# A change to a kernel

A Trainium2 kernel in raw Bass. Each change is traced through the code before it is run; then its result is given, and at the end why.

## The inputs

From the reference program:

~~~python
kernel_name = 'mk_gnn_preln_d2_gnn_r8_db41d7'
~~~

The reference program's inputs, by name, type and shape:

~~~text
x: float32 [6250, 256]
src: int32 [100000]
dst: int32 [100000]
edge_type_16: int32 [100000]
L0_gnn_Wf: float32 [16, 256, 256]
L0_gnn_Wb: float32 [16, 256, 256]
L0_gnn_loop_weight: float32 [256, 256]
L0_gnn_forward_bias: float32 [256]
L0_gnn_backward_bias: float32 [256]
L0_gnn_self_bias: float32 [256]
L1_gnn_W: float32 [256, 256]
L1_gnn_att_src: float32 [8, 32]
L1_gnn_att_dst: float32 [8, 32]
L1_gnn_bias: float32 [256]
~~~

## The kernel

This version passes the check below. Parts that the changes do not touch are left out, as marked.

~~~python
from contextlib import ExitStack
import concourse.bass as bass
from concourse import mybir
F32 = mybir.dt.float32
F16 = mybir.dt.float16
BF16 = mybir.dt.bfloat16
I16 = mybir.dt.int16
I32 = mybir.dt.int32
ALU = mybir.AluOpType
ACT = mybir.ActivationFunctionType
AX = mybir.AxisListType
P = 128
# ... lines 13 to 16 left out
class Link:
    def __init__(self, eng, sem):
        self.eng, self.sem, self.base, self.k = eng, sem, 0, 0
    def loop(self, i, per):
        self.start, self.per = self.base + self.k, per
        self.base = self.start + i * per
        self.k = 0
    def end_loop(self, n):
        assert self.k == self.per, (self.k, self.per)
        self.base, self.k = self.start + n * self.per, 0
    def __call__(self, ins, wait=True):
        ins.then_inc(self.sem, 1)
        self.k += 1
        if wait:
            self.eng.wait_ge(self.sem, self.base + self.k)
def build(nc, x, src, dst, typ, wf, wb, wloop, bf, bb, bself, w1, att_src, att_dst, b1, out):
    N, D = x.shape
    H, F_HEAD = att_src.shape
    R = wf.shape[0]
    E = src.shape[0]
    NB = -(-N // P)
    HALF = 8
# ... lines 39 to 44 stand in the diff
    TQ = T // 16
    IT2 = T // 16
    ARENA = 85120 // 4
    WREG = max(R * 2 * D, NB * D, 2 * T * H)
    SB = 7
    assert NB % SB == 0
    OB = 8
    OG = (NB - 1) // OB
    FULL = E // P
    REST = E - FULL * P
    with ExitStack() as ctx:
        def sb(name, shape, dt):
            return ctx.enter_context(nc.sbuf_tensor(name, shape, dt))
        def sem(name):
            return ctx.enter_context(nc.semaphore(name))
        bank = [ctx.enter_context(nc.psum_tensor(f"bank{i}", [P, 512], F32)) for i in range(8)]
        iota_row = sb("iota_row", [P, T], F16)
        iota_part = sb("iota_part", [P, 1], F32)
        ident16 = sb("ident16", [P, P], F16)
        ident32 = sb("ident32", [P, P], F32)
# ... lines 65 to 70 stand in the diff
            size = {F32: 4, I32: 4, F16: 2, BF16: 2}[dt]
            n = 1
            for d in shape:
                n *= d
            words = -(-n * size // 4)
            assert at % 4 == 0 and at // 4 + words <= ARENA, (at, words)
            v = arena[:, at // 4:at // 4 + words]
            if dt != F32:
                v = v.bitcast(dt)
            v = v[:, 0:n]
            if len(shape) == 2:
                v = v.rearrange("p (a b) -> p a b", b=shape[1])
            if len(shape) == 3:
                v = v.rearrange("p (a b c) -> p a b c", b=shape[1], c=shape[2])
            return v, at + 4 * words
        col, at = carve(0, [3, TG * P], I32)
        sort_at = at
# ... lines 88 to 95 stand in the diff
        oloc, at = carve(at, [STEP, P], F16)
        oblk, at = carve(at, [STEP, NB], F16)
        olocT16, at = carve(at, [STEP, P], F16)
        olocT32, at = carve(at, [STEP, P], F32)
        oblkT_all, at = carve(at, [STEP, P], F16)
        oblkT = oblkT_all[0:64]
# ... lines 102 to 113 stand in the diff
        ckb, at = carve(at, [T], F32)
        sort_end = at
        accf, at = carve(0, [NB * (D + H)], F32)
        rows, at = carve(at, [16, D + H], F32)
        acc0 = accf[:, 0:NB * D]
        oh, at = carve(at, [16, P], F32)
        ohT, at = carve(at, [16, P], F32)
        segmax, at1 = carve(0, [TQ * P], F32)
        locT, at1 = carve(at1, [TQ * P], F16)
# ... lines 123 to 127 left out
        wrel = wreg[:, 0:R * 2 * D].rearrange("p (r c o) -> p r c o", c=2, o=D)
# ... lines 129 to 134 left out
        sblk = [sb(f"sblk{s}", [P, T], I16) for s in range(2)]
        deg = [sb(f"deg{s}", [P, NB], F32) for s in range(2)]
        inv = [sb(f"inv{s}", [P, NB], F32) for s in range(2)]
# ... lines 138 to 144 left out
        minus1 = sb("minus1", [P, 1], F32)
        xin = sb("xin", [P, D], F32)
        xh = sb("xh", [P, D], F32)
        hT = sb("hT", [P, 2, P], F32)
        stage = sb("stage", [P, 2, 4 * D], F32)
# ... lines 150 to 173 left out
        hTd = scratch("hTd", (NB * P, 2 * P))
# ... lines 175 to 184 left out
        dv = sem("dv")
        a_oh = sem("a_oh")
        a_used = sem("a_used")
# ... lines 188 to 190 left out
        s_oh = sem("s_oh")
        s_tr = sem("s_tr")
        s_trcopied = sem("s_trcopied")
        s_c = sem("s_c")
        s_h = sem("s_h")
        s_g = sem("s_g")
        s_eq = sem("s_eq")
        s_rk = sem("s_rk")
        s_pos = sem("s_pos")
        p_oh = sem("p_oh")
# ... lines 201 to 206 left out
        w_in = sem("w_in")
        wb_in = sem("wb_in")
# ... lines 209 to 218 left out
        hT_in = sem("hT_in")
        loop_psum = sem("loop_psum")
        self_ready = sem("self_ready")
        self_out = sem("self_out")
# ... lines 223 to 229 stand in the diff
        oh_ready = sem("oh_ready")
        agg_done = sem("agg_done")
        acc_free = sem("acc_free")
# ... lines 233 to 270 left out
        pace = sem("pace")
# ... lines 272 to 274 left out
        w_all = sem("w_all")
# ... lines 276 to 280 left out
        gathered = [sem(f"gathered{u}") for u in range(16)]
        stage_sem = [[sem(f"table_out{s}_{j}") for j in range(2)] for s in range(2)]
# ... lines 283 to 289 left out
        def _(sp):
# ... lines 291 to 310 left out
            sp.dma_start(wrel, wf.rearrange("r (c i) o -> i r c o", i=P)).then_inc(w_in, 16)
            def table_rows(s, it):
                rows_of = table[s].rearrange("(n r) d -> n (r d)", r=R)
                for j in range(4):
                    sp.wait_ge(rel_copied, 8 * (s * NB + it) + 2 * (j + 1))
                    sp.dma_start(rows_of[bass.ds(it * P, P), j * 4 * D:(j + 1) * 4 * D], stage[:, j % 2, :]).then_inc(stage_sem[s][j % 2], 16)
            with sp.Fori(0, NB) as it:
                sp.wait_ge(xin_used, it + 1)
                sp.dma_start(xin[:, :], xpad[bass.ds(it * P, P), :]).then_inc(xin_in, 16)
                sp.wait_ge(hT_ready, it + 1)
                sp.dma_start(hTd[bass.ds(it * P, P), :], hT[:, :, :].rearrange("p c n -> p (c n)")).then_inc(hT_out, 16)
# ... lines 322 to 337 stand in the diff
                sp.wait_ge(n_grow, it + 1)
                sp.dma_start(gtab[bass.ds(it * P, P), :], grow[:, 0:D + H]).then_inc(n_out, 16)
                sp.dma_start(stab[bass.ds(it * P, P), :], grow[:, D:D + H]).then_inc(n_out, 16)
# ... lines 341 to 350 left out
        def _(pool):
            link = Link(pool, consts)
            pool.iota(iota_row[:, :], pattern=[[1, T]], base=0, channel_multiplier=0, allow_small_or_imprecise_dtypes=True).then_inc(consts, 1)
            pool.iota(iota_part[:, :], pattern=[[0, 1]], base=0, channel_multiplier=1, allow_small_or_imprecise_dtypes=True).then_inc(consts, 1)
            link.base = 2
            link(pool.memset(ident16[:, :], 0.0))
            link(pool.affine_select(out=ident16[:, :], in_=ident16[:, :], compare_op=ALU.not_equal, fill=1.0, base=0, pattern=[[-1, P]], channel_multiplier=1))
# ... lines 358 to 368 stand in the diff
                    for h in range(2):
                        half = 2 * (k * IT2 + it) + h
                        pool.wait_ge(free, half + 1)
                        pool.sem_inc(pace, 1)
                        pool.tensor_copy(idxst[:, h, :], idx[:, bass.ds(it * 16 + h * HALF, HALF)]).then_inc(idx_copied, 1)
                        pool.wait_ge(idx_copied, half + 1)
                        pool.sem_inc(pace, 1)
# ... lines 376 to 381 stand in the diff
                    pool.wait_ge(stage_sem[s][q], 16 * (2 * NB + 1))
                gather(s, table[s], lambda u: rows[:, u, 0:D], sidx[s], rows_free)
            pool.wait_ge(n_out, 32 * NB + 32)
            pool.wait_ge(idx_ready, 1)
# ... lines 386 to 392 stand in the diff
                act.wait_ge(col_psum, n + 1)
                nc.scalar.copy(col[:, n // TG, (n % TG) * P:(n % TG + 1) * P], bank[n % 2][:, 0:P]).then_inc(col_taken, 1)
            act.wait_ge(var_ready, 1)
            nc.scalar.activation(rstd[:, :], mv[:, :, 1], ACT.Sqrt, bias=eps[:, 0:1]).then_inc(std_ready, 1)
            act.wait_ge(consts, NCONST)
            act.sem_inc(hT_out, 16)
# ... lines 399 to 432 stand in the diff
            with act.Fori(0, NB) as it:
                act.wait_ge(n_T, it + 1)
                nc.scalar.activation(hT[:, :, :], bank[0][:, 0:2 * P].rearrange("p (c n) -> p c n", n=P), ACT.Relu).then_inc(n_hT, 1)
                act.wait_ge(n_out, 32 * (it + 1))
                act.sem_inc(pace, 1)
                act.wait_ge(n_psum, it + 1)
                nc.scalar.copy(grow[:, :], bank[1][:, 0:D + 2 * H]).then_inc(n_grow, 1)
            with act.Fori(0, IT2) as it:
                for h in range(2):
                    for u in range(h * HALF, (h + 1) * HALF):
                        act.wait_ge(gathered[u], 16 * (2 * IT2 + it + 1))
# ... lines 444 to 459 left out
            with act.Fori(0, IT2) as it:
# ... lines 461 to 466 left out
                for h in range(2):
                    for u in range(h * HALF, (h + 1) * HALF):
                        act.wait_ge(gathered[u], 16 * (3 * IT2 + it + 1))
                    act.sem_inc(pace, 1)
                    nc.scalar.copy(rows[:, h * HALF:(h + 1) * HALF, D:D + H], score[:, h * HALF:(h + 1) * HALF, :]).then_inc(weights_in, 1)
        @block.tensor
        def _(pe):
            pe.wait_ge(consts, NCONST)
            pe.wait_ge(nat_ready, 1)
            for n in range(NG):
                if n >= 2:
# ... lines 478 to 483 stand in the diff
                if s:
                    pe.wait_ge(p_taken, s)
                nc.tensor.matmul(bank[6][:, 0:NB], zero16[:, 0:P], zero16[:, 0:NB], start=True, stop=False)
# ... lines 487 to 493 stand in the diff
                nc.tensor.matmul(bank[6][:, 0:NB], zero16[:, 0:P], zero16[:, 0:NB], start=False, stop=True).then_inc(a_done, 1)
# ... lines 495 to 563 stand in the diff
                        mm.then_inc(p_used, 1)
                for c in range(2):
# ... lines 566 to 584 stand in the diff
                    mm = nc.tensor.transpose(bank[0][:, c * P:(c + 1) * P], xh[:, c * P:(c + 1) * P], ident32[:, :])
                mm.then_inc(n_T, 1)
                pe.wait_ge(n_hT, it + 1)
                pe.wait_ge(n_used, it + 1)
                for c in range(2):
                    mm = nc.tensor.matmul(bank[1][:, 0:D + 2 * H], hT[:, c, :], w1x[:, c, :], start=(c == 0), stop=(c == 1))
                mm.then_inc(n_psum, 1)
            pe.wait_ge(gm_T, 1)
            nc.tensor.transpose(bank[2][0:H, 0:P], gmd[:, :], ident32[:, :]).then_inc(gm_mm, 1)
# ... lines 594 to 596 left out
            with pe.Fori(0, TQ) as q:
                pe.wait_ge(f_stage, q + 1)
                for j in range(2):
                    mm = nc.tensor.transpose(bank[0][:, j * P:(j + 1) * P], stg[:, j, :], ident32[:, :])
# ... lines 601 to 604 left out
            with pe.Fori(0, IT2) as it:
                for h in range(2):
                    pe.wait_ge(oh_ready, 16 * (2 * IT2 + it) + HALF * (h + 1))
                    for u in range(HALF):
                        mm = nc.tensor.matmul(bank[2 + h][:, u * H:(u + 1) * H], oh[:, h * HALF + u, :],
# ... lines 610 to 612 left out
            with pe.Fori(0, IT2) as it:
                for q in range(4):
# ... lines 615 to 617 left out
                    for u in range(4):
                        mm = nc.tensor.transpose(bank[q % 2][:, u * P:(u + 1) * P], oh[:, 4 * q + u, :], ident32[:, :])
                    mm.then_inc(l_T, 1)
                pe.wait_ge(l_ohT, 4 * it + 4)
                for u in range(16):
                    if u % HALF == 0:
                        blks = load_blocks(mybir.EngineType.PE, 0, it * 16 + u)
                    blk = blks[u % HALF]
                    mm = nc.tensor.matmul(bank[2][:, u * 2 * H:(u + 1) * 2 * H], ohT[:, u, :],
                                          tab2[:, bass.ds(blk * 2 * H, 2 * H)], start=True, stop=True)
                mm.then_inc(l_look, 1)
                for h in range(2):
# ... lines 630 to 636 stand in the diff
        @block.vector
        def _(dve):
            V = nc.vector
            link = Link(dve, dv)
            V.memset(nat[:, 1:3, :, :], 0).then_inc(dv, 1)
            link.base = 1
# ... lines 643 to 665 left out
            dve.wait_ge(w_all, 16 * 8)
            for c in range(2):
                for j in range(2):
                    link(V.tensor_tensor(xh[:, :], w1x[:, c, 0:D], att_rows[:, j, :], ALU.mult))
                    link(V.tensor_reduce(w1x[:, c, D + j * H:D + (j + 1) * H], xh[:, :].rearrange("p (h f) -> p h f", h=H), AX.X, ALU.add))
            dve.sem_inc(xin_used, 1)
            dve.sem_inc(self_out, 16)
            dve.wait_ge(consts, NCONST)
# ... lines 674 to 708 stand in the diff
                dve.wait_ge(b_tot, 2 * (s + 1))
                link(V.tensor_scalar(toti[:, :], bank[7][:, 0:NB], 127.0, None, ALU.add))
                link(V.tensor_scalar(toti[:, :], toti[:, :], 7, None, ALU.arith_shift_right))
                link(V.tensor_copy(tot[:, :], toti[:, :]))
# ... lines 713 to 743 stand in the diff
                            dve.sem_inc(xin_used, 1)
                            dve.wait_ge(loop_psum, it + 1)
                            V.scalar_tensor_tensor(selfst[:, :], bank[7][:, 0:D], 2.0, selfst[:, :], ALU.mult, ALU.add).then_inc(self_ready, 1)
                link.end_loop(ITS)
# ... lines 748 to 768 stand in the diff
                    link(V.tensor_scalar(sloc[s][:, cs], bank[c][:, 0:TH], -1.0, None, ALU.add))
                    link(V.tensor_copy(ckb[:, cs], bank[2 + c][:, 0:TH]))
                    link(V.scalar_tensor_tensor(sidx[s][:, cs], bank[4 + c][:, 0:TH], 1024.0, ckb[:, cs], ALU.mult, ALU.add))
                dve.sem_inc(p_taken, 1)
            for s in range(2):
                link(V.tensor_scalar(has[s][:, :], deg[s][:, :], 0.0, None, ALU.is_gt), wait=False)
                link(V.tensor_scalar(inv[s][:, :], deg[s][:, :], 1.0, None, ALU.max))
# ... lines 776 to 782 stand in the diff
            def blocks_of(s, t):
                return load_blocks(mybir.EngineType.DVE, s, t)
            dve.wait_ge(acc_in, 16)
            for s in range(2):
                with dve.Fori(0, IT2) as it:
                    for h in range(2):
                        dve.wait_ge(rows_free, 2 * (s * IT2 + it) + h + 1)
                        dve.sem_inc(pace, 1)
                        blks = blocks_of(s, it * 16 + h * HALF)
                        one_hots_ready(s, it, h)
                        for u in range(h * HALF, (h + 1) * HALF):
                            blk = blks[u % HALF]
# ... lines 795 to 803 stand in the diff
                for s in range(2):
                    a = acc0[:, bass.ds(b * D, D)]
                    link(V.scalar_tensor_tensor(a, bias_rows[:, 1 + s, :], has[s][:, bass.ds(b, 1)], a, ALU.mult, ALU.add))
            link.end_loop(NB)
# ... lines 808 to 877 left out
            with dve.Fori(0, IT2) as it:
# ... lines 879 to 889 left out
                def message(u):
                    dve.wait_ge(gathered[u], 16 * (3 * IT2 + it + 1))
                    r = rows[:, u, 0:D].rearrange("p (h f) -> p h f", h=H)
                    V.tensor_tensor(r, r, score[:, u, :].unsqueeze(2).to_broadcast([P, H, F_HEAD]), ALU.mult).then_inc(msg_ready, 1)
                def add(u, blk):
# ... lines 895 to 901 stand in the diff
                    for u in range(h * HALF, (h + 1) * HALF):
                        message(u)
                        if u % HALF >= 2:
                            add(u - 2, blks[u % HALF - 2])
# ... lines 906 to 912 stand in the diff
            link(V.reciprocal(rden[:, :, :], rden[:, :, :]))
            dve.wait_ge(x1_in, 16)
            groups = [(g * OB, OB) for g in range(OG)] + [(NB - 1, 1)]
            for b0, n in groups:
                for b in range(b0, b0 + n):
                    r = af[:, b, 0:D].rearrange("p (h f) -> p h f", h=H)
                    link(V.tensor_tensor(r, r, rden[:, b, :].unsqueeze(2).to_broadcast([P, H, F_HEAD]), ALU.mult), wait=False)
                    link(V.tensor_tensor(x_all[:, b, :], x_all[:, b, :], bias_rows[:, 3, :], ALU.add))
# ... lines 921 to 938 left out
~~~

## The check

Each version is built for the chip and then run in the instruction-level simulator with its race detector on. The run must end, and the outputs must be finite and agree with the reference within bounds. A version can fail by a data race, a semaphore race, a deadlock, NaN or inf, wrong values, a read of memory that it has not written, or a refusal by the build. The simulator fills memory that was never written with NaN and refuses most reads of bytes that still belong to an earlier tile.

## Change 1, to the kernel above

~~~diff
--- before.py
+++ after.py
@@ -39,6 +39,8 @@
     STEP = 2 * HALF
     ET = -(-E // (P * STEP)) * STEP
     ITS = ET // STEP
+    EC = ET + STEP
+    STEPS = 2 * ITS + 2
     TG = -(-ET // P)
     T = -(-(E // P + NB) // 16) * 16
     TH = T // 2
@@ -65,6 +67,7 @@
         before16 = sb("before16", [P, P], F16)
         above32 = sb("above32", [P, P], F32)
         ones32 = sb("ones32", [P, P], F32)
+        ones16 = sb("ones16", [P, P], F16)
         zero16 = sb("zero16", [P, 512], F16)
         arena = sb("arena", [P, ARENA], F32)
         def carve(at, shape, dt):
@@ -88,8 +91,8 @@
         nat, at = carve(at, [3, TG, P], I32)
         natf, at = carve(at, [3, TG, P], F32)
         at = sort_at
-        keyloc, at = carve(at, [ET], F32)
-        keyblk, at = carve(at, [ET], F32)
+        keyloc, at = carve(at, [EC], F32)
+        keyblk, at = carve(at, [EC], F32)
         pay, at = carve(at, [3, ET], F32)
         tmpi, at = carve(at, [2, ET], I32)
         posf, at = carve(at, [ET], F32)
@@ -102,12 +105,13 @@
         hist, at = carve(at, [STEP, NB], F32)
         gsel, at = carve(at, [HALF, NB], F32)
         gs, at = carve(at, [HALF], F32)
-        rk, at = carve(at, [STEP], F32)
-        junk, at = carve(at, [P], F16)
+        equal, at = carve(at, [HALF, P], F16)
+        blkT, at = carve(at, [T], F16)
         cnt, at = carve(at, [NB], F32)
         tot, at = carve(at, [NB], F32)
         toti, at = carve(at, [NB], I32)
         tend, at = carve(at, [NB], F32)
+        tendT, at = carve(at, [1], F32)
         ohi, at = carve(at, [4, T], F16)
         olo, at = carve(at, [4, 3 * P], F16)
         olo = olo.rearrange("p a (k e) -> p a k e", e=P)
@@ -223,7 +227,13 @@
         self_stored = sem("self_stored")
         rel_psum = sem("rel_psum")
         rel_copied = sem("rel_copied")
-        node_mm_done = sem("node_mm_done")
+        tend_ready = sem("tend_ready")
+        tend_psum = sem("tend_psum")
+        tend_cmp = sem("tend_cmp")
+        blk_psum = sem("blk_psum")
+        blk_taken = sem("blk_taken")
+        s_wide = sem("s_wide")
+        s_rank = sem("s_rank")
         acc_in = sem("acc_in")
         idx_copied = sem("idx_copied")
         rows_free = sem("rows_free")
@@ -322,16 +332,16 @@
                 sp.wait_ge(self_ready, it + 1)
                 sp.dma_start(xself[bass.ds(it * P, P), :], selfst[:, :]).then_inc(self_out, 16)
                 table_rows(0, it)
-            sp.wait_ge(node_mm_done, NB)
+            sp.wait_ge(rel_psum, 8 * NB)
             sp.dma_start(wrel, wb.rearrange("r (c i) o -> i r c o", i=P)).then_inc(wb_in, 16)
             sp.wait_ge(hT_out, 16 * (NB + 1))
-            with sp.Fori(0, NB) as it:
-                sp.wait_ge(node_mm_done, NB + it)
-                sp.dma_start(hT[:, :, :].rearrange("p c n -> p (c n)"), hTd[bass.ds(it * P, P), :]).then_inc(hT_in, 16)
-                table_rows(1, it)
             sp.wait_ge(p_taken, 2)
             sp.wait_ge(self_out, 16 * (NB + 1))
             sp.dma_start(acc0.rearrange("p (b d) -> p b d", d=D), xself.rearrange("(b p) d -> p b d", p=P)).then_inc(acc_in, 16)
+            with sp.Fori(0, NB) as it:
+                sp.wait_ge(rel_psum, 8 * (NB + it))
+                sp.dma_start(hT[:, :, :].rearrange("p c n -> p (c n)"), hTd[bass.ds(it * P, P), :]).then_inc(hT_in, 16)
+                table_rows(1, it)
             sp.wait_ge(x1_ready, 1)
             sp.dma_start(x1d.rearrange("(b p) d -> p b d", p=P), acc0.rearrange("p (b d) -> p b d", d=D)).then_inc(x1_out, 16)
             with sp.Fori(0, NB) as it:
@@ -358,11 +368,12 @@
             link(pool.memset(ident32[:, :], 0.0))
             link(pool.affine_select(out=ident32[:, :], in_=ident32[:, :], compare_op=ALU.not_equal, fill=1.0, base=0, pattern=[[-1, P]], channel_multiplier=1))
             link(pool.memset(before16[:, :], 0.0))
-            link(pool.affine_select(out=before16[:, :], in_=before16[:, :], compare_op=ALU.is_gt, fill=-1.0, base=0, pattern=[[-1, P]], channel_multiplier=1))
+            link(pool.affine_select(out=before16[:, :], in_=before16[:, :], compare_op=ALU.is_gt, fill=-1.0, base=0, pattern=[[1, P]], channel_multiplier=-1))
             link(pool.memset(above32[:, :], 1.0))
             link(pool.affine_select(out=above32[:, :], in_=above32[:, :], compare_op=ALU.is_gt, fill=0.0, base=0, pattern=[[1, P]], channel_multiplier=-1))
             link(pool.memset(ones32[:, :], 1.0))
             link(pool.memset(zero16[:, :], 0.0))
+            link(pool.memset(ones16[:, :], 1.0))
             link(pool.memset(oblkT[:, :, :], 0.0))
             def gather(k, from_table, to, idx, free):
                 with pool.Fori(0, IT2) as it:
@@ -376,6 +387,16 @@
                         for u in range(HALF):
                             pool.indirect_dma_start(to(h * HALF + u), None, from_table,
                                                     bass.IndirectOffsetOnAxis(idxst[:, h, u:u + 1], 0)).then_inc(gathered[h * HALF + u], 16)
+            for s in range(2):
+                def widen(n, h):
+                    pool.wait_ge(s_trcopied, 2 * (s * (STEPS - 1) + n) + 1)
+                    pool.sem_inc(pace, 1)
+                    hs = slice(h * HALF, (h + 1) * HALF)
+                    pool.tensor_copy(olocT32[:, hs, :], olocT16[:, hs, :]).then_inc(s_wide, 1)
+                widen(0, 0)
+                with pool.Fori(0, ITS) as it:
+                    widen(2 * it + 1, 1)
+                    widen(2 * it + 2, 0)
             pool.wait_ge(p_taken, 2)
             for s in range(2):
                 for q in range(2):
@@ -386,7 +407,7 @@
             gather(2, stab, lambda u: ast[:, u, :], sidx[0], rows_free)
             pool.wait_ge(b_stage, TQ)
             gather(3, gtab, lambda u: rows[:, u, :], sidx[0], rows_free)
-        NCONST = 13
+        NCONST = 14
         @block.scalar
         def _(act):
             for n in range(NG):
@@ -399,34 +420,38 @@
             for s in range(2):
                 for q in range(2):
                     act.sem_inc(stage_sem[s][q], 16)
+            def relation_rows(s, it, groups, b0):
+                for g in groups:
+                    n = 8 * (s * NB + it) + g
+                    if g % 2 == 0:
+                        act.wait_ge(stage_sem[s][g // 2 % 2], 16 * (2 * it + g // 4 + 1))
+                        act.sem_inc(pace, 1)
+                    act.wait_ge(rel_psum, n + 1)
+                    nc.scalar.copy(stage[:, g // 2 % 2, (g % 2) * 2 * D:(g % 2 + 1) * 2 * D], bank[b0 + g % 2][:, :]).then_inc(rel_copied, 1)
             for s in range(2):
-                def relation_rows(it, groups):
-                    for g in groups:
-                        n = 8 * (s * NB + it) + g
-                        if g % 2 == 0:
-                            act.wait_ge(stage_sem[s][g // 2 % 2], 16 * (2 * it + g // 4 + 1))
-                            act.sem_inc(pace, 1)
-                        act.wait_ge(rel_psum, n + 1)
-                        nc.scalar.copy(stage[:, g // 2 % 2, (g % 2) * 2 * D:(g % 2 + 1) * 2 * D], bank[6 + g % 2][:, :]).then_inc(rel_copied, 1)
+                def turned(n, h):
+                    hs = slice(h * HALF, (h + 1) * HALF)
+                    act.wait_ge(s_tr, s * (STEPS - 1) + n + 1)
+                    nc.scalar.copy(olocT16[:, hs, :], bank[0][:, :].bitcast(F16).rearrange("p (t e) -> p t e", e=P)).then_inc(s_trcopied, 1)
+                    nc.scalar.copy(oblkT[0:NB, hs, :], bank[1][0:NB, :].bitcast(F16).rearrange("p (t e) -> p t e", e=P)).then_inc(s_trcopied, 1)
+                turned(0, 0)
                 with act.Fori(0, ITS) as it:
                     for h in range(2):
-                        step = 2 * (s * ITS + it) + h
-                        hs = slice(h * HALF, (h + 1) * HALF)
-                        act.wait_ge(s_tr, step + 1)
-                        t16 = bank[0][:, :].bitcast(F16).rearrange("p (t e) -> p t e", e=P)
-                        nc.scalar.copy(olocT16[:, hs, :], t16).then_inc(s_trcopied, 1)
-                        nc.scalar.copy(olocT32[:, hs, :], t16).then_inc(s_trcopied, 1)
-                        nc.scalar.copy(oblkT[0:NB, hs, :], bank[1][0:NB, :].bitcast(F16).rearrange("p (t e) -> p t e", e=P)).then_inc(s_trcopied, 1)
+                        n = 2 * it + h + 1
+                        act.wait_ge(s_eq, s * 2 * ITS + n)
+                        act.wait_ge(s_rank, s * 2 * ITS + n)
+                        for c in range(2):
+                            nc.scalar.activation(equal[:, 4 * c:4 * c + 4, :], bank[4 + c][:, :].rearrange("p (t e) -> p t e", e=P), ACT.Relu,
+                                                 bias=minus1[:, 0:1]).then_inc(s_rk, 1)
+                        turned(n, (h + 1) % 2)
                         if h == 0 and s == 0:
                             act.wait_ge(hT_out, 16 * (it + 1))
                             act.wait_ge(xT_psum, it + 1)
                             nc.scalar.activation(hT[:, :, :], bank[6][:, 0:2 * P].rearrange("p (c n) -> p c n", n=P), ACT.Relu).then_inc(hT_ready, 1)
-                        act.wait_ge(s_eq, step + 1)
-                        for u in range(HALF):
-                            nc.scalar.activation(junk, bank[4 + u // 4][:, (u % 4) * P:(u % 4 + 1) * P], ACT.Relu, bias=minus1[:, 0:1],
-                                                 accum_out=rk[:, h * HALF + u:h * HALF + u + 1]).then_inc(s_rk, 1)
-                            act.wait_ge(s_rk, step * HALF + u + 1)
-                        relation_rows(it, range(4 * h, 4 * h + 4))
+                        if s == 0:
+                            relation_rows(0, it, range(4 * h, 4 * h + 4), 6)
+            with act.Fori(0, NB) as it:
+                relation_rows(1, it, range(8), 0)
             act.wait_ge(var_ready, 2)
             nc.scalar.activation(rstd[:, :], mv[:, :, 1], ACT.Sqrt, bias=eps[:, 0:1]).then_inc(std_ready, 1)
             act.sem_inc(n_out, 32)
@@ -478,6 +503,14 @@
                     pe.wait_ge(col_taken, n - 1)
                 nc.tensor.transpose(bank[n % 2][:, 0:P], natf[:, n // TG, n % TG, :], ident32[:, :]).then_inc(col_psum, 1)
             pe.wait_ge(col_taken, NG)
+            def relations(s, it, groups, b0):
+                for g in groups:
+                    n = 8 * (s * NB + it) + g
+                    if g > 1 or s == 1:
+                        pe.wait_ge(rel_copied, n - 1)
+                    for c in range(2):
+                        mm = nc.tensor.matmul(bank[b0 + g % 2][:, :], hT[:, c, :], wrel[:, 2 * g:2 * g + 2, c, :], start=(c == 0), stop=(c == 1))
+                    mm.then_inc(rel_psum, 1)
             pe.sem_inc(a_used, 2)
             pe.sem_inc(p_used, 4)
             for s in range(2):
@@ -487,7 +520,7 @@
                 with pe.Fori(0, ITS) as it:
                     for h in range(2):
                         step = 2 * (s * ITS + it) + h
-                        pe.wait_ge(a_oh, step + 1)
+                        pe.wait_ge(a_oh, (HALF + 1) * (step + 1))
                         for u in range(h * HALF, h * HALF + HALF):
                             mm = nc.tensor.matmul(bank[6][:, 0:NB], oloc[:, u, :], oblk[:, u, :], start=False, stop=False)
                         mm.then_inc(a_used, 1)
@@ -495,69 +528,74 @@
                 pe.wait_ge(b_cnt, s + 1)
                 nc.tensor.matmul(bank[7][:, 0:NB], ones32[:, :], cnt[:, :], start=True, stop=True).then_inc(b_tot, 1)
                 nc.tensor.matmul(bank[7][:, 64:64 + NB], above32[:, :], cnt[:, :], start=True, stop=True).then_inc(b_tot, 1)
-                pe.wait_ge(w_in if s == 0 else wb_in, 16)
-                pe.wait_ge(w_all, 16 * 8)
-                def relations(it, groups):
-                    for g in groups:
-                        n = 8 * (s * NB + it) + g
-                        if g > 1:
-                            pe.wait_ge(rel_copied, n - 1)
-                        for c in range(2):
-                            mm = nc.tensor.matmul(bank[6 + g % 2][:, :], hT[:, c, :], wrel[:, 2 * g:2 * g + 2, c, :], start=(c == 0), stop=(c == 1))
-                        mm.then_inc(rel_psum, 1)
+                pe.wait_ge(tend_ready, s + 1)
+                nc.tensor.transpose(bank[4][0:NB, 0:P], tend[:, :], ident32[:, :]).then_inc(tend_psum, 1)
+                pe.wait_ge(tend_cmp, s + 1)
+                for c in range(2):
+                    mm = nc.tensor.matmul(bank[4 + c][:, 0:TH], ones16[0:NB - 1, :], blkT[0:NB - 1, c * TH:(c + 1) * TH], start=True, stop=True)
+                mm.then_inc(blk_psum, 1)
+                pe.wait_ge(blk_taken, 2 * (s + 1))
+                def turn(n, h):
+                    pe.wait_ge(s_oh, (HALF + 1) * (s * STEPS + n + 1))
+                    t16 = bank[0][:, :].bitcast(F16).rearrange("p (t e) -> p t e", e=P)
+                    b16 = bank[1][:, :].bitcast(F16).rearrange("p (t e) -> p t e", e=P)
+                    for u in range(HALF):
+                        nc.tensor.transpose(t16[:, u, :], oloc[:, h * HALF + u, :], ident16[:, :])
+                        mm = nc.tensor.transpose(b16[0:NB, u, :], oblk[:, h * HALF + u, :], ident16[:, :])
+                    mm.then_inc(s_tr, 1)
+                    for u in range(HALF):
+                        mm = nc.tensor.matmul(bank[2][:, u * NB:(u + 1) * NB], oloc[:, h * HALF + u, :], oblk[:, h * HALF + u, :], start=True, stop=True)
+                    mm.then_inc(s_c, 1)
+                turn(0, 0)
+                if s == 0:
+                    pe.wait_ge(w_in, 16)
+                    pe.wait_ge(w_all, 16 * 8)
+                    pe.sem_inc(s_rank, 1)
                 with pe.Fori(0, ITS) as it:
                     for h in range(2):
-                        step = 2 * (s * ITS + it) + h
-                        us = range(h * HALF, h * HALF + HALF)
-                        pe.wait_ge(s_oh, step + 1)
-                        t16 = bank[0][:, :].bitcast(F16).rearrange("p (t e) -> p t e", e=P)
-                        b16 = bank[1][:, :].bitcast(F16).rearrange("p (t e) -> p t e", e=P)
-                        for u in us:
-                            nc.tensor.transpose(t16[:, u % HALF, :], oloc[:, u, :], ident16[:, :])
-                            mm = nc.tensor.transpose(b16[0:NB, u % HALF, :], oblk[:, u, :], ident16[:, :])
-                        mm.then_inc(s_tr, 1)
-                        for u in us:
-                            q = u % HALF
-                            mm = nc.tensor.matmul(bank[2][:, q * NB:(q + 1) * NB], oloc[:, u, :], oblk[:, u, :], start=True, stop=True)
-                        mm.then_inc(s_c, 1)
+                        n = 2 * it + h + 1
+                        pe.wait_ge(s_trcopied, 2 * (s * (STEPS - 1) + n))
+                        for u in range(HALF):
+                            o = bank[4 + u // 4][:, (u % 4) * P:(u % 4 + 1) * P]
+                            q = h * HALF + u
+                            nc.tensor.matmul(o, olocT16[:, q, :], olocT16[:, q, :], start=True, stop=False)
+                            nc.tensor.matmul(o, oblkT[:, q, :], oblkT[:, q, :], start=False, stop=False)
+                            mm = nc.tensor.matmul(o, ident16[:, :], before16[:, :], start=False, stop=True)
+                        mm.then_inc(s_eq, 1)
+                        pe.wait_ge(s_h, HALF * (s * (STEPS - 1) + n))
+                        turn(n, (h + 1) % 2)
                         if h == 0 and s == 0:
                             pe.wait_ge(xh_ready, it + 1)
                             for c in range(2):
                                 mm = nc.tensor.transpose(bank[6][:, c * P:(c + 1) * P], xh[:, c * P:(c + 1) * P], ident32[:, :])
                             mm.then_inc(xT_psum, 1)
-                        pe.wait_ge(s_trcopied, 3 * (step + 1))
-                        for u in us:
-                            q = u % HALF
-                            o = bank[4 + q // 4][:, (q % 4) * P:(q % 4 + 1) * P]
-                            nc.tensor.matmul(o, olocT16[:, u, :], olocT16[:, u, :], start=True, stop=False)
-                            nc.tensor.matmul(o, oblkT[:, u, :], oblkT[:, u, :], start=False, stop=False)
-                            mm = nc.tensor.matmul(o, ident16[:, :], before16[:, :], start=False, stop=True)
-                        mm.then_inc(s_eq, 1)
-                        pe.wait_ge(s_h, (step + 1) * HALF)
-                        for u in us:
-                            q = u % HALF
-                            mm = nc.tensor.matmul(bank[3][:, q * NB:(q + 1) * NB], olocT32[:, u, :], hist[:, u, :], start=True, stop=True)
+                        pe.wait_ge(s_wide, s * (STEPS - 1) + n)
+                        for u in range(HALF):
+                            q = h * HALF + u
+                            nc.tensor.matmul(bank[3][:, u * NB:(u + 1) * NB], olocT32[:, q, :], hist[:, q, :], start=True, stop=True)
+                        pe.wait_ge(s_rk, 2 * (s * 2 * ITS + n))
+                        for u in range(HALF):
+                            c = HALF * NB + u
+                            mm = nc.tensor.matmul(bank[3][:, c:c + 1], equal[:, u, :], ones16[:, 0:1], start=True, stop=True)
                         mm.then_inc(s_g, 1)
+                        pe.sem_inc(s_rank, 1)
                         if h == 0 and s == 0:
                             pe.wait_ge(hT_ready, it + 1)
                             for c in range(2):
                                 mm = nc.tensor.matmul(bank[7][:, 0:D], hT[:, c, :], wl[:, c, :], start=(c == 0), stop=(c == 1))
                             mm.then_inc(loop_psum, 1)
                             pe.wait_ge(self_ready, it + 1)
-                        if h == 0 and s == 1:
-                            pe.wait_ge(hT_in, 16 * (it + 1))
-                        relations(it, range(4 * h, 4 * h + 4))
-                        if h == 1:
-                            pe.wait_ge(rel_copied, 8 * (s * NB + it) + 8)
-                            pe.sem_inc(node_mm_done, 1)
-                        pe.wait_ge(s_rk, (step + 1) * HALF)
+                        if s == 0:
+                            relations(0, it, range(4 * h, 4 * h + 4), 6)
+                            if h == 1:
+                                pe.wait_ge(rel_copied, 8 * (it + 1))
                 pe.wait_ge(s_pos, s + 1)
                 for c in range(2):
                     for k in range(3):
                         nc.tensor.matmul(bank[2 * k + c][:, 0:TH], zero16[:, 0:P], zero16[:, 0:TH], start=True, stop=False)
                 with pe.Fori(0, ET // 4) as it:
                     for u in range(4):
-                        pe.wait_ge(p_oh, 4 * (s * (ET // 4) + it) + u + 1)
+                        pe.wait_ge(p_oh, 4 * (4 * (s * (ET // 4) + it) + u + 1))
                         for k in range(3):
                             for c in range(2):
                                 mm = nc.tensor.matmul(bank[2 * k + c][:, 0:TH], olo[:, u, k, :], ohi[:, u, c * TH:(c + 1) * TH], start=False, stop=False)
@@ -566,19 +604,26 @@
                     for k in range(3):
                         mm = nc.tensor.matmul(bank[2 * k + c][:, 0:TH], zero16[:, 0:P], zero16[:, 0:TH], start=False, stop=True)
                 mm.then_inc(p_done, 1)
-            def sum_tiles(k):
-                with pe.Fori(0, IT2) as it:
-                    for h in range(2):
-                        half = 2 * (k * IT2 + it) + h
-                        for u in range(h * HALF, (h + 1) * HALF):
-                            pe.wait_ge(oh_ready, HALF * half + u % HALF + 1)
-                            pe.wait_ge(gathered[u], 16 * (k * IT2 + it + 1))
-                            pe.wait_ge(acc_free, 16 * (k * IT2 + it) + u + 1)
-                            nc.tensor.matmul(bank[u % 8][:, 0:D], oh[:, u, :], rows[:, u, 0:D], start=True, stop=True).then_inc(agg_done, 1)
-                        pe.wait_ge(agg_done, 16 * (k * IT2 + it) + (h + 1) * HALF)
-                        pe.sem_inc(rows_free, 1)
-            for k in range(2):
-                sum_tiles(k)
+            def sum_tiles(k, it, nodes):
+                for h in range(2):
+                    half = 2 * (k * IT2 + it) + h
+                    for u in range(h * HALF, (h + 1) * HALF):
+                        pe.wait_ge(oh_ready, HALF * half + u % HALF + 1)
+                        pe.wait_ge(gathered[u], 16 * (k * IT2 + it + 1))
+                        pe.wait_ge(acc_free, 16 * (k * IT2 + it) + u + 1)
+                        nc.tensor.matmul(bank[4 + u % 4][:, 0:D], oh[:, u, :], rows[:, u, 0:D], start=True, stop=True).then_inc(agg_done, 1)
+                        if nodes and u % 2:
+                            relations(1, it, [u // 2], 0)
+                    pe.wait_ge(agg_done, 16 * (k * IT2 + it) + (h + 1) * HALF)
+                    pe.sem_inc(rows_free, 1)
+            pe.wait_ge(wb_in, 16)
+            with pe.Fori(0, NB) as it:
+                pe.wait_ge(hT_in, 16 * (it + 1))
+                sum_tiles(0, it, True)
+            with pe.Fori(NB, IT2) as it:
+                sum_tiles(0, it, False)
+            with pe.Fori(0, IT2) as it:
+                sum_tiles(1, it, False)
             with pe.Fori(0, NB) as it:
                 pe.wait_ge(n_xh, it + 1)
                 for c in range(2):
@@ -630,7 +675,7 @@
                     for u in range(h * HALF, (h + 1) * HALF):
                         pe.wait_ge(msg_ready, 16 * it + u + 1)
                         pe.wait_ge(weights_in, 2 * it + h + 1)
-                        pe.wait_ge(acc_free, 16 * (2 * IT2 + it) + u + 1 - 4)
+                        pe.wait_ge(acc_free, 16 * (2 * IT2 + it) + u + 1)
                         nc.tensor.matmul(bank[4 + u % 4][:, 0:D + H], oh[:, u, :], rows[:, u, :], start=True, stop=True).then_inc(agg_done, 1)
                     pe.wait_ge(agg_done, 16 * (2 * IT2 + it) + (h + 1) * HALF)
                     pe.sem_inc(rows_free, 1)
@@ -674,35 +719,34 @@
             dve.wait_ge(col_taken, NG)
             for s in range(2):
                 key, other = (col[:, s, 0:ET], col[:, 1 - s, 0:ET])
+                link(V.memset(keyblk[:, ET:EC], -1.0), wait=False)
+                link(V.memset(keyloc[:, ET:EC], 0.0), wait=False)
                 ty = col[:, 2, 0:ET]
                 link(V.tensor_scalar(tmpi[:, 0, :], key, 7, None, ALU.arith_shift_right), wait=False)
                 link(V.tensor_scalar(tmpi[:, 1, :], key, 127, None, ALU.bitwise_and))
-                link(V.tensor_copy(keyblk[:, :], tmpi[:, 0, :]), wait=False)
-                link(V.tensor_copy(keyloc[:, :], tmpi[:, 1, :]))
+                link(V.tensor_copy(keyblk[:, 0:ET], tmpi[:, 0, :]), wait=False)
+                link(V.tensor_copy(keyloc[:, 0:ET], tmpi[:, 1, :]))
                 link(V.tensor_scalar(posf[:, :], key, 0.0, None, ALU.is_ge))
-                link(V.scalar_tensor_tensor(pay[:, 0, :], keyloc[:, :], 1.0, posf[:, :], ALU.add, ALU.mult))
+                link(V.scalar_tensor_tensor(pay[:, 0, :], keyloc[:, 0:ET], 1.0, posf[:, :], ALU.add, ALU.mult))
                 link(V.scalar_tensor_tensor(pay[:, 1, :], other, 16.0, ty, ALU.mult, ALU.add))
                 link(V.tensor_tensor(tmpi[:, 0, :], pay[:, 1, :], posf[:, :], ALU.mult))
                 link(V.tensor_scalar(tmpi[:, 1, :], tmpi[:, 0, :], 1023, None, ALU.bitwise_and))
                 link(V.tensor_copy(pay[:, 1, :], tmpi[:, 1, :]))
                 link(V.tensor_scalar(tmpi[:, 1, :], tmpi[:, 0, :], 10, None, ALU.arith_shift_right))
                 link(V.tensor_copy(pay[:, 2, :], tmpi[:, 1, :]))
-                def one_hots(it, h, per_link):
-                    q = h * HALF
-                    for u in range(q, q + HALF):
-                        V.tensor_scalar(oloc[:, u, :], iota_row[:, 0:P], keyloc[:, bass.ds(it * STEP + u, 1)], None, ALU.is_equal).then_inc(dv, 1)
-                        link.k += 1
-                    kb = keyblk[:, bass.ds(it * STEP + q, HALF)].unsqueeze(2).to_broadcast([P, HALF, NB])
+                def local_one_hots(t, h, done):
+                    for u in range(HALF):
+                        V.tensor_scalar(oloc[:, h * HALF + u, :], iota_row[:, 0:P], keyloc[:, bass.ds(t + u, 1)], None, ALU.is_equal).then_inc(done, 1)
+                def block_one_hots(t, h, done):
+                    kb = keyblk[:, bass.ds(t, HALF)].unsqueeze(2).to_broadcast([P, HALF, NB])
                     ib = iota_row[:, 0:NB].unsqueeze(1).to_broadcast([P, HALF, NB])
-                    return V.tensor_tensor(oblk[:, q:q + HALF, :], ib, kb, ALU.is_equal)
+                    V.tensor_tensor(oblk[:, h * HALF:(h + 1) * HALF, :], ib, kb, ALU.is_equal).then_inc(done, 1)
                 with dve.Fori(0, ITS) as it:
-                    link.loop(it, 2 * HALF + 2)
                     for h in range(2):
-                        step = 2 * (s * ITS + it) + h
-                        dve.wait_ge(a_used, step + 1)
-                        link(one_hots(it, h, None))
-                        dve.sem_inc(a_oh, 1)
-                link.end_loop(ITS)
+                        dve.wait_ge(a_used, 2 * (s * ITS + it) + h + 1)
+                        dve.sem_inc(pace, 1)
+                        local_one_hots(it * STEP + h * HALF, h, a_oh)
+                        block_one_hots(it * STEP + h * HALF, h, a_oh)
                 dve.wait_ge(a_done, s + 1)
                 link(V.tensor_copy(cnt[:, :], bank[6][:, 0:NB]))
                 V.tensor_copy(deg[s][:, :], cnt[:, :]).then_inc(b_cnt, 1)
@@ -713,31 +757,39 @@
                 link(V.tensor_tensor_scan(tend[:, :], tot[:, :], tot[:, :], 0.0, ALU.add, ALU.bypass))
                 link(V.tensor_tensor(tot[:, :], tend[:, :], tot[:, :], ALU.subtract))
                 link(V.scalar_tensor_tensor(hist[:, 0, :], tot[:, :], 128.0, bank[7][:, 64:64 + NB], ALU.mult, ALU.add))
-                link(V.memset(ckb[:, :], 0.0))
-                for b in range(NB - 1):
-                    link(V.scalar_tensor_tensor(ckb[:, :], iota_row[:, :], tend[:, b:b + 1], ckb[:, :], ALU.is_ge, ALU.add))
-                link(V.tensor_copy(sblk[s][:, :], ckb[:, :]))
-                PER = 2 * (HALF + 1 + 3) + (1 if s == 0 else 0)
+                dve.sem_inc(tend_ready, 1)
+                dve.wait_ge(tend_psum, s + 1)
+                link(V.tensor_copy(tendT[0:NB, :], bank[4][0:NB, 0:1]))
+                V.tensor_scalar(blkT[0:NB, :], iota_row[0:NB, :], tendT[0:NB, 0:1], None, ALU.is_ge).then_inc(tend_cmp, 1)
+                dve.wait_ge(blk_psum, s + 1)
+                for c in range(2):
+                    V.tensor_copy(sblk[s][:, c * TH:(c + 1) * TH], bank[4 + c][:, 0:TH]).then_inc(blk_taken, 1)
+                def count_on(n, h):
+                    for u in range(HALF):
+                        q = h * HALF + u
+                        if u or n is not 0:
+                            dve.wait_ge(s_h, HALF * (s * (STEPS - 1) + n) + u)
+                        V.tensor_tensor(hist[:, (q + 1) % STEP, :], hist[:, q, :], bank[2][:, u * NB:(u + 1) * NB], ALU.add).then_inc(s_h, 1)
+                for n in range(2):
+                    local_one_hots(n * HALF, n, s_oh)
+                    block_one_hots(n * HALF, n, s_oh)
+                dve.wait_ge(s_c, s * (STEPS - 1) + 1)
+                count_on(0, 0)
                 with dve.Fori(0, ITS) as it:
-                    link.loop(it, PER)
+                    link.loop(it, 2 * 3 + (1 if s == 0 else 0))
                     if s == 0:
                         dve.wait_ge(xin_in, 16 * (it + 1))
                         V.tensor_scalar(xh[:, :], xin[:, :], mv2[:, bass.ds(2 * it, 1)], rstd[:, bass.ds(it, 1)], ALU.subtract, ALU.mult).then_inc(xh_ready, 1)
                     for h in range(2):
-                        step = 2 * (s * ITS + it) + h
-                        q = h * HALF
-                        link(one_hots(it, h, None))
-                        dve.sem_inc(s_oh, 1)
-                        dve.wait_ge(s_c, step + 1)
-                        for u in range(HALF):
-                            n = q + u
-                            V.tensor_tensor(hist[:, (n + 1) % STEP, :], hist[:, n, :], bank[2][:, u * NB:(u + 1) * NB], ALU.add).then_inc(s_h, 1)
-                            dve.wait_ge(s_h, step * HALF + u + 1)
-                        dve.wait_ge(s_g, step + 1)
-                        link(V.tensor_tensor(gsel[:, :, :], bank[3][:, 0:HALF * NB].rearrange("p (t b) -> p t b", b=NB), oblk[:, q:q + HALF, :], ALU.mult))
+                        n = 2 * it + h + 1
+                        local_one_hots(it * STEP + (h + 2) * HALF, h, s_oh)
+                        dve.wait_ge(s_g, s * 2 * ITS + n)
+                        link(V.tensor_tensor(gsel[:, :, :], bank[3][:, 0:HALF * NB].rearrange("p (t b) -> p t b", b=NB), oblk[:, h * HALF:(h + 1) * HALF, :], ALU.mult))
+                        block_one_hots(it * STEP + (h + 2) * HALF, h, s_oh)
                         link(V.tensor_reduce(gs[:, :], gsel[:, :, :], AX.X, ALU.add))
-                        dve.wait_ge(s_rk, (step + 1) * HALF)
-                        link(V.tensor_tensor(posf[:, bass.ds(it * STEP + q, HALF)], gs[:, :], rk[:, q:q + HALF], ALU.add))
+                        link(V.tensor_tensor(posf[:, bass.ds(it * STEP + h * HALF, HALF)], gs[:, :], bank[3][:, HALF * NB:HALF * (NB + 1)], ALU.add))
+                        dve.wait_ge(s_c, s * (STEPS - 1) + n + 1)
+                        count_on(n, (h + 1) % 2)
                         if h == 0 and s == 0:
                             dve.wait_ge(self_out, 16 * (it + 1))
                             link(V.tensor_tensor(selfst[:, :], xin[:, :], bias_rows[:, 0, :], ALU.add))
@@ -748,21 +800,18 @@
                 link(V.tensor_copy(tmpi[:, 0, :], posf[:, :]))
                 link(V.tensor_scalar(tmpi[:, 1, :], tmpi[:, 0, :], 7, None, ALU.arith_shift_right), wait=False)
                 link(V.tensor_copy(posf[:, :], tmpi[:, 0, :]))
-                link(V.tensor_copy(keyblk[:, :], tmpi[:, 1, :]), wait=False)
+                link(V.tensor_copy(keyblk[:, 0:ET], tmpi[:, 1, :]), wait=False)
                 link(V.tensor_scalar(tmpi[:, 0, :], tmpi[:, 0, :], 127, None, ALU.bitwise_and))
-                link(V.tensor_copy(keyloc[:, :], tmpi[:, 0, :]))
+                link(V.tensor_copy(keyloc[:, 0:ET], tmpi[:, 0, :]))
                 dve.sem_inc(s_pos, 1)
                 with dve.Fori(0, ET // 4) as it:
                     for u in range(4):
                         dve.wait_ge(p_used, 4 * (s * (ET // 4) + it) + u + 1)
                         t = bass.ds(it * 4 + u, 1)
-                        V.tensor_scalar(ohi[:, u, :], iota_row[:, :], keyblk[:, t], None, ALU.is_equal).then_inc(dv, 1)
+                        dve.sem_inc(pace, 1)
+                        V.tensor_scalar(ohi[:, u, :], iota_row[:, :], keyblk[:, t], None, ALU.is_equal).then_inc(p_oh, 1)
                         for k in range(3):
-                            V.tensor_scalar(olo[:, u, k, :], iota_row[:, 0:P], keyloc[:, t], pay[:, k, t], ALU.is_equal, ALU.mult).then_inc(dv, 1)
-                        n = 16 * it + 4 * u + 4
-                        dve.wait_ge(dv, link.base + link.k + n)
-                        dve.sem_inc(p_oh, 1)
-                link.base += 4 * ET
+                            V.tensor_scalar(olo[:, u, k, :], iota_row[:, 0:P], keyloc[:, t], pay[:, k, t], ALU.is_equal, ALU.mult).then_inc(p_oh, 1)
                 dve.wait_ge(p_done, s + 1)
                 for c in range(2):
                     cs = slice(c * TH, (c + 1) * TH)
@@ -776,7 +825,7 @@
                 link(V.reciprocal(inv[s][:, :], inv[s][:, :]))
                 link(V.tensor_tensor(inv[s][:, :], inv[s][:, :], has[s][:, :], ALU.mult))
             dve.sem_inc(rows_free, 2)
-            dve.sem_inc(acc_free, 8)
+            dve.sem_inc(acc_free, 4)
             def one_hots_ready(s, it, h):
                 for u in range(h * HALF, (h + 1) * HALF):
                     V.tensor_scalar(oh[:, u, :], iota_row[:, 0:P], sloc[s][:, bass.ds(it * 16 + u, 1)], None, ALU.is_equal).then_inc(oh_ready, 1)
@@ -795,9 +844,9 @@
                             a = acc0[:, bass.ds(blk * D, D)]
                             tg = 16 * (s * IT2 + it) + u
                             dve.wait_ge(agg_done, tg + 1)
-                            dve.wait_ge(acc_free, 8 + tg)
-                            V.scalar_tensor_tensor(a, bank[u % 8][:, 0:D], inv[s][:, bass.ds(blk, 1)], a, ALU.mult, ALU.add).then_inc(acc_free, 1)
-            dve.wait_ge(acc_free, 8 + 2 * T)
+                            dve.wait_ge(acc_free, 4 + tg)
+                            V.scalar_tensor_tensor(a, bank[4 + u % 4][:, 0:D], inv[s][:, bass.ds(blk, 1)], a, ALU.mult, ALU.add).then_inc(acc_free, 1)
+            dve.wait_ge(acc_free, 4 + 2 * T)
             acc3 = acc0.rearrange("p (b d) -> p b d", d=D)
             with dve.Fori(0, NB) as b:
                 link.loop(b, 2)
@@ -895,7 +944,7 @@
                     a = accf[:, bass.ds(blk * (D + H), D + H)]
                     tg = 16 * (2 * IT2 + it) + u
                     dve.wait_ge(agg_done, tg + 1)
-                    dve.wait_ge(acc_free, 8 + tg)
+                    dve.wait_ge(acc_free, 4 + tg)
                     V.tensor_tensor(a, a, bank[4 + u % 4][:, 0:D + H], ALU.add).then_inc(acc_free, 1)
                 for h in range(2):
                     blks = blocks_of(0, it * 16 + h * HALF)
@@ -906,7 +955,7 @@
                     add(u - 1, blks[HALF - 2])
                     add(u, blks[HALF - 1])
             link.end_loop(IT2)
-            dve.wait_ge(acc_free, 8 + 3 * T)
+            dve.wait_ge(acc_free, 4 + 3 * T)
             dve.sem_inc(fin_start, 1)
             af = accf.rearrange("p (b d) -> p b d", d=D + H)
             link(V.tensor_scalar(rden[:, :, :], af[:, :, D:D + H], TINY, None, ALU.max))
~~~

### Trace

1. The diff in order.
- Sizes: adds EC = ET + 16 and STEPS = 2·ITS + 2.
- Buffers: adds `ones16`, `equal`, `blkT`, `tendT`; widens `keyloc`/`keyblk`; drops `rk` and `junk`.
- Semaphores: adds the `tend_*`, `blk_*`, `s_wide`, `s_rank` set and drops `node_mm_done`.
- SP: loads `acc0` before the second `hT` loop.
- Pool: turns `before16` round, adds `ones16` (NCONST 14), and gains `widen`, which writes `olocT32`.
- ACT: pipelined `turned`, `equal` copies, and relation rows for s=1 moved later onto banks 0/1.
- PE: block map on banks 4/5, `turn(n, h)` one half ahead, rank column in bank 3, relations inside `sum_tiles`, aggregation on banks 4 to 7.
- DVE: one-hots ahead by two halves, `count_on`, `p_oh` attached to instructions, `acc_free` seeded with 4.

2. Shapes. `groups` covers 8·OG + 1 blocks and NB is a multiple of 7 with `oblkT` at 64 partitions, so NB = 49. The s=0 loop loads one node block per trip, so ITS = 49, ET = 784, EC = 800, STEPS = 100. Taking E near 100000 gives T = 832, TH = 416, IT2 = 52, TG = 7. `bank[b0 + g % 2][:, :]` holds 2·D, so D = 256.

3. Arena words in order: col 2688, key buffers to 4288, pay 6640, tmpi 8208, posf 8992, oloc 10016, oblk 10408, olocT16 11432, olocT32 13480, oblkT 14504, hist 15288, gsel/gs 15688, equal 16200, blkT 16616, the four NB vectors and tendT 16813, ohi 18477, olo 19245, ckb 20077. That is 80308 of 85120 bytes and fits.

4. Does the turned rank still count earlier edges? `before16[p, j]` is now 0 for j > p and -1 otherwise. `equal[p, j]` is 1 for a match with p < j. The product `equal.T @ ones16` gives, at j, the count of earlier matches. Columns reach 8·49 + 8 = 400, inside bank 3. The values are right.

5. Block map: `tend` has identical rows, its transpose gives 49 partitions, `blkT` is written for 0:49, and 48 rows are summed. `tend_cmp` orders PE's rewrite of bank 4 after DVE's read, and `blk_taken` at 2(s+1) orders the eq matmuls after the copies.

6. One-hot pipeline. DVE posts 9 per half: two in the prologue plus 98 is 100 = STEPS, and PE asks 9·(s·100+n+1). At n=1 DVE rewrites `oloc` half 0; it has already passed `s_c` ≥ 1, so turn 0 is finished. `oblk` half 0 follows `link(... gsel ...)`. The last index is 48·16 + 24 + 8 = 800, exactly EC, and the tail was memset.

7. Counters. `s_h`: 8 per count, 99 counts per s; PE asks 8·(99s+n). `hist` starts each s from slot 0, and the final wrapped write to half h's first slot follows `s_g`. Bank 2 is rewritten after `s_h`, and bank 3 after the same wait, which follows the linked reads. These close.

8. `equal` reuse: `pe.sem_inc(s_rank, 1)` runs on the sequencer, so it does not prove that the rank matmuls finished. ACT also waits for `s_eq` of n, posted by a later PE matmul. The Trainium skill's TensorE page says matmuls complete in program order, so that wait covers the previous rank reads.

9. Middle trip of the transposed copies: PE at n waits `s_trcopied` ≥ 2·(99s+n), covering turns 0..n-1, then `turn(n)` rewrites banks 0/1. ACT's `turned(n)` rewrites the half whose eq at n-1 is done. Pool's `widen(n-2)` of that half is covered since PE passed `s_wide` ≥ 99s+n-1 before its `s_rank` increment. The middle holds.

10. Last trip, n = 98. Who waits for turn 98's copies? PE waits for `s_trcopied` 2·(99s+98), then issues `turn(98, 0)`. ACT does the `s_rk` copies first, then `turned(98, 0)`, taking `s_trcopied` to 2·(99s+99). PE's remaining waits are `s_wide` ≥ 99s+98 (widen indices up to 97), `s_rk` (before `turned` in ACT order), then `s_pos`. For s=0 PE also waits for `rel_copied`, posted by later ACT instructions. For s=1 the `if s == 0` guard removes that.

11. So with s=1, ACT reads `bank[0]` and `bank[1]` in `turned(98, 0)`, while PE goes on to `nc.tensor.matmul(bank[2 * k + c][:, 0:TH], zero16...` after `pe.wait_ge(s_pos, s + 1)`. Does DVE's chain to `s_pos` carry ACT's completion? DVE waits for `s_g`, `s_c`, `s_h` and its own `dv`; none follows `turned(98)`. The largest PE wait on `s_trcopied` is 2·197 = 394, while the copies post 395 and 396. Nothing orders the read against the write. The old code waited 3·(step+1) in the same step.

12. The same tail on Pool: `widen(98, 0)` posts `s_wide` 99 in s=0, but PE asks at most 98 there. In s=1 ACT's `turned(0, 0)` waits only for `s_tr`, then rewrites `olocT16` half 0, which that widen may still read. PE first asks for `s_wide` 100 at n=1 of s=1, after that rewrite was allowed.

13. At the end of s=1, SP waits for `p_taken` 2 and `self_out`, then writes `acc0`, words 0 to 12544. `widen(98, 0)` writes `olocT32` half 0, words 11432 to 12456, and ACT writes `olocT16` half 0, words 10408 to 10920. SP has no wait that follows either.

14. Remaining places. `p_oh` gives 16 per trip, and PE asks 4·(4·(...)+u+1). `acc_free` seeded 4 matches four banks and the waits 4+tg. Relations run for u = 1, 3, ..., 15, g = 0..7, for 49 trips, then 3 plain trips. `hT_in` is fed after `acc_in`, with SP waiting for `rel_psum` 8·(49+it), so no cycle appears. The contents of `wreg` at other times are in left-out lines and are not judged.

15. Weighing: arithmetic, space and counts hold, and no deadlock was found. The extra look-ahead turn leaves its ACT copies in s=1, and its Pool widening in both passes, without a PE wait before the buffers are reused. The first conflict met is Pool's read of `olocT16` against ACT's rewrite at the start of s=1, followed by banks 0/1 and the `acc0` load. Timing would usually hide them, but a detector working from ordering should report a data race.

Verdict before the run: it fails with a data race (chance of passing: 17 in 100).

### Result

The version failed with a data race.

~~~text
RaceCondition: Single-core race (core 0)
WRITE(arena) without proper synchronization with prior op READ(arena) which is Pool instruction #118, but this WRITE is only synchronized with Pool instructions through #117.
Prior Instruction I-293 :  PL TensorCopy out=[dt.float32@arena_set+11432:[[21280, 128], [1, 1024]]] in=[dt.float16@arena_set+20816:[[42560, 128], [1, 1024]]]  update:S[s_wide]++1
Current Instruction I-810 : ACT TensorCopy wait:S[s_tr]>=100 out=[dt.float16@arena_set+20816:[[42560, 128], [1, 1024]]] in=[dt.float16@bank0_set:[[1024, 128], [1, 1024]]]  update:S[s_trcopied]++1
  Fi
~~~

## Trying a fix

Step 12 found it: I-293 is `widen(98, 0)` of s=0, and I-810, waiting for `s_tr` 100, is `turned(0, 0)` of s=1. PE must take both final counts before `s_pos`; that one place also closes steps 11 and 13.

~~~diff
--- before.py
+++ after.py
@@ -590,4 +590,6 @@
                             if h == 1:
                                 pe.wait_ge(rel_copied, 8 * (it + 1))
+                pe.wait_ge(s_trcopied, 2 * (s + 1) * (STEPS - 1))
+                pe.wait_ge(s_wide, (s + 1) * (STEPS - 1))
                 pe.wait_ge(s_pos, s + 1)
                 for c in range(2):
~~~

Each s posts 198 copies and 99 widenings, so both waits can be met: neither producer needs a later PE instruction. The next `s_tr`, the matmuls into banks 0 and 1, and through `p_done` and `p_taken` the `acc0` load and the gathers then follow them. A second fault in left-out lines, such as other users of banks or `wreg`, remains the main risk; the printed counts close. Chance of passing: 83 in 100.

The patched version passed the check.

The run bears out that the patch closes the reported pair, though both waits passed together and the patched version was not run on a chip. By the printed code the wait for `s_wide` is the one that closes it: `s_trcopied` counts ACT's copies, not Pool's last widening. "PE must take both final counts" is too strong: for this pair an ACT wait for `s_wide` before `turned(0, 0)` of s=1 would do. The patch is a cure and keeps the look-ahead. It gives up overlap of the last widening with the position matmuls, whose operands do not need it.

## Why change 1 failed

A rewrite of a buffer by another engine must be ordered after the buffer's last reader, by a direct wait or by a chain of waits that carries that reader's completion; the checker asks for such an order. Before the change ACT widened straight from the bank, so `olocT16` had no Pool reader. The Trainium skill's architecture page calls unsynchronized concurrent access a real hazard. On a chip, the s=0 placement and s=1 counting lie between the two, so a late Pool read is improbable but not excluded.

The trace in hindsight. Step 12 decided it: the same half of `olocT16`, PE's largest request of 98 in s=0 against a posted 99, and the rewrite in s=1. Its pair is the reported one.

The message agrees with two derived sizes: `s_tr>=100` fits STEPS 100, and word 10408 = 10016 + 392 fits NB 49. The row of 21280 elements is ARENA. T = 832 follows from E = 100000 in the printed inputs and NB = 49; the race does not need it.

Steps 11 and 13 hold by the printed counts, though no message showed their pairs. In the patched version PE asks in s=1 for 396 on `s_trcopied` and 198 on `s_wide`. The first puts ACT's reads of banks 0 and 1 before the position matmuls. Both counts reach SP through `p_done` and `p_taken`, so the `acc0` load follows ACT's and Pool's last writes.

To carry over. When a loop is pipelined one step ahead or a copy moves to another engine, compare the final semaphore value each producer posts with the largest value any consumer waits for. Where the posted value is larger, some wait, direct or through a chain, must still order the extra last step before the buffer is reused by the next pass, another phase or an aliased load. In s=0 the wait for `rel_copied` did this for ACT's last reads of banks 0 and 1.
